# A change to a kernel

A Trainium2 kernel in raw Bass for eight cores. Each change is traced through the code before it is run; then its result is given, and at the end why.

## The inputs

From the reference program:

~~~python
kernel_name = 'mk_xattn_ffn_d4_seqx_r8_05b3f1'
~~~

The reference program's inputs, by name, type and shape, before any split over the cores:

~~~text
x: float32 [4, 256, 256]
ctx_2048: float32 [4, 256, 256]
itok_BxS_0_1023: int32 [4, 256]
itok_BxS_13_99985: int32 [4, 256]
mask_BxS2_bk0: bool [4, 256]
L0_ffn_w1: float32 [704, 256]
L0_ffn_w2: float32 [256, 704]
L0_ffn_w3: float32 [704, 256]
L1_ffn_router_w: float32 [8, 256]
L1_ffn_w1: float32 [8, 352, 256]
L1_ffn_w2: float32 [8, 256, 176]
L2_xattn_W_kvc: float32 [256, 64]
L2_xattn_W_dq: float32 [256, 96]
L2_xattn_W_uq: float32 [96, 2048]
L2_xattn_W_qr: float32 [96, 1024]
L2_xattn_W_uk: float32 [64, 2048]
L2_xattn_W_kr: float32 [64, 64]
L2_xattn_W_uv: float32 [64, 2048]
L2_xattn_W_o: float32 [2048, 256]
L2_ffn_gate_weight: float32 [32, 256]
L2_ffn_gate_up_proj: float32 [32, 192, 256]
L2_ffn_down_proj: float32 [32, 256, 96]
L3_ffn_Wq: float32 [256, 256]
L3_ffn_Wk: float32 [256, 256]
L3_ffn_Wv: float32 [256, 256]
L3_ffn_Wo: float32 [256, 256]
L3_ffn_w_ln1: float32 [256]
L3_ffn_w_ln2: float32 [256]
L3_ffn_Wr: float32 [8, 256]
L3_ffn_Wg: float32 [8, 512, 256]
L3_ffn_Wu: float32 [8, 512, 256]
L3_ffn_Wd: float32 [8, 256, 512]
~~~

## The kernel

This version passes the check below. Parts that the changes do not touch are left out, as marked.

~~~python
from contextlib import ExitStack
import numpy as np
import concourse.bass as bass
from concourse import mybir
F32 = mybir.dt.float32
BF16 = mybir.dt.bfloat16
F32R = mybir.dt.float32r
I32 = mybir.dt.int32
U8 = mybir.dt.uint8
ALU = mybir.AluOpType
ACT = mybir.ActivationFunctionType
AX = mybir.AxisListType
NCORES = 8
P = 128
B, S, D = 4, 256, 256
T = S
NT = T // P
KD = D // P
# ... lines 19 to 29 left out
SCALE2 = 1.0 / float(np.sqrt(HD2 + R2))
H3, HD3 = 16, 16
HP3 = 32
SCALE3 = 1.0 / float(np.sqrt(HD3))
VOCAB, E_TOK = 12500, 4
PAIRS = H2 // 2
QUADS = NT * H2 // 4
QUADS3 = H3 // 4
MOES = {"moe1": dict(E=8, F=176, same=False), "moe2": dict(E=32, F=96, same=False), "moe3": dict(E=4, F=256, same=True)}
first = 0
for m in MOES.values():
    m["N"] = m["E"] * m["F"] // P
# ... lines 42 to 44 left out
ORDER1 = [e * (P + REST1) + f for some in (range(P), range(P, P + REST1)) for e in range(MOES["moe1"]["E"]) for f in some]
# ... lines 46 to 78 left out
FIRST_FILLS = (("own", 0, 4), ("rope", 0, 7), ("own", 1, 5), ("own", 2, 2), ("own", 3, 3), ("rope", 1, 6))
# ... lines 80 to 94 left out
        self.eng, self.sem, self.n = eng, sem, 0
# ... lines 96 to 100 left out
def build(nc, a, out):
    ctx = ExitStack()
    with ctx:
        def sb(name, shape, dt=F32):
            return ctx.enter_context(nc.sbuf_tensor(name, shape, dt))
        sems = {}
        def sem(name):
            if name not in sems:
                sems[name] = ctx.enter_context(nc.semaphore(name))
            return sems[name]
        def arena(name, size, whole_dt=F32):
            whole = sb(name, [P, size // 4], whole_dt)
            end = [0]
            def piece(shape, dt=whole_dt, at=None):
                n = int(np.prod(shape[1:])) * mybir.dt.size(dt) // 4
# ... lines 116 to 124 left out
        ps = ctx.enter_context(nc.psum_tensor("ps", [P, 8, 512], F32))
# ... lines 126 to 147 left out
        w1T, w3T = (big([P, KD * F0]) for _ in range(2))
        w2T = big([FC0, NC0 * D])
        w1q, w3q = (big([P, KD, F0], BF16) for _ in range(2))
# ... lines 151 to 154 left out
        qs = [[big([P, 2, S], at=0 if j == 0 and p == 0 else None) for p in range(2)] for j in range(4)]
        E = [big([P, 4, S]) for _ in range(4)]
        ET = [big([P, 8, P]) for _ in range(2)]
        oT = [big([P, 8, P]) for _ in range(NT)]
        Wq3, Wk3 = (big([P, KD, H3 * HP3]) for _ in range(2))
        Wv3 = big([P, KD, D])
        Wo3 = big([P, QUADS3, D])
        wln1, wln2 = big([P, D]), big([P, D])
        v3 = big([P, NT, H3, HP3], at=0)
        kept_sg, kept_u = big([P, KEPT, T], at=16 * 1024), big([P, KEPT, T])
        rounded = arena("rounded", 41 * 1024, F32R)
        h_hi, h_lo = ([rounded([P, 2 * T]) for _ in range(2)] for _ in range(2))
        down_hi, down_lo = ([rounded([P, D]) for _ in range(DOWN_SLOTS)] for _ in range(2))
        gate_hi, gate_lo = ([rounded([P, 2 * D]) for _ in range(GATE_SLOTS)] for _ in range(2))
        absolute = rounded([P, NC0 * D], at=0)
        q_hi, q_lo = rounded([P, 4, 2, S], at=0), rounded([P, 4, 2, S])
        small = arena("small", 16 * 1024)
        xq, xqT = small([P, NT, D], BF16), small([P, KD, T], BF16)
        ctxq = small([P, KD, S], BF16)
        ctxqf = ctxq.rearrange("p k s -> p (k s)")
        sg0, h0_first = small([P, 2, F0H]), small([P, 2, F0H])
        hq = [small([P, F0], BF16) for _ in range(NT)]
        hqT = [small([FC0, NC0, P], BF16) for _ in range(NT)]
        E1, ET1 = small([P, NT, S], at=0), small([P, NT, S])
        sg4, h4 = ([small([P, T], at=0 if j == 0 and n == 0 else None) for j in range(2)] for n in range(2))
# ... lines 180 to 186 stand in the diff
        early = len(units)
        units += [raw[:, 2 * j:2 * j + 2, :].rearrange("p r n -> p (r n)") for j in range(RAW // 2)]
        before_attn3 = len(units)
        units += [big([P, UNIT], at=16 * 1024 if j == 0 else None) for j in range(4)]
        gu4_hi = [rounded([P, KD, 512], at=0 if j == 0 else None) for j in range(SPLIT4)]
        gu4_lo = [rounded([P, KD, 512]) for _ in range(SPLIT4)]
        owner = sb("owner", [P, 32], BF16)
        owners1 = sb("owners1", [P, MOES["moe1"]["E"], REST1], BF16)
        cw_parts = sb("cw_parts", [P, NT, P], BF16)
        cwT, cwT3 = sb("cwT", [P, T], BF16), sb("cwT3", [P, T], BF16)
        amc, amx = (sb(n, [P, NT * KD]) for n in ("amc", "amx"))
        ds, qs8 = (sb(n, [P, 2, NT * KD]) for n in ("ds", "qs8"))
        dsx, dsw, qsx, qsw = ds[:, 0, :], ds[:, 1, :], qs8[:, 0, :], qs8[:, 1, :]
        amc_top, amc_diag = sb("amc_top", [4, 1]), sb("amc_diag", [4, 4])
        sxw = sb("sxw", [P, NT, KD, 2])
        wsum, wmean, wscale = (sb(n, [P, 3]) for n in ("wsum", "wmean", "wscale"))
        amr, deq, qsc, gsc, usc = (sb(n, [P, NT]) for n in ("amr", "deq", "qsc", "gsc", "usc"))
        amh, qsh, dqh = (sb(n, [P, NT]) for n in ("amh", "qsh", "dqh"))
        mask_words = sb("mask_words", [P, S // 4], I32)
        mask_all = mask_words[:, :].bitcast(U8)
        maskneg = sb("maskneg", [1, S], BF16)
        valid = sb("valid", [P, 1])
        mx1, es1, rs1 = (sb(n, [P, NT]) for n in ("mx1", "es1", "rs1"))
        logit, left = (sb(n, [P, NT, 48]) for n in ("logit", "left"))
        top, pick = (sb(n, [P, NT, 8]) for n in ("top", "pick"))
# ... lines 212 to 216 left out
        prob, cw = sb("prob", [P, NT, 32]), sb("cw", [P, NT, 32])
        router1, router2, router4 = sb("router1", [P, KD, 8]), sb("router2", [P, KD, 32]), sb("router4", [P, KD, E4])
        tok, seg = sb("tok", [P, NT], I32), sb("seg", [P, NT], I32)
        tge = sb("tge", [P, E_TOK, NT])
        segf, segl = sb("segf", [P, NT]), sb("segl", [P, NT])
        Wkvc, Wdq, Wkr = sb("Wkvc", [P, KD, KVC]), sb("Wdq", [P, KD, QC]), sb("Wkr", [KVC, R2])
        absorbed = arena("absorbed", 12 * 1024)
        Aq, Aqr = absorbed([QC, H2, P]), absorbed([QC, H2, R2])
        owners2 = absorbed([P, 32, MOES["moe2"]["F"]], BF16, at=0)
        Ak, Akr = sb("Ak", [KVC, P]), sb("Akr", [KVC, P])
        Bo = sb("Bo", [P, H2 // 2, D])
        h0 = (h0_first, Bo[:, H2 // 4:, :].rearrange("p j d -> p (j d)")[:, 0:F0].rearrange("p (a b) -> p a b", a=2))
        ctx_scaled = Bo[:, 0:2, :].rearrange("p j d -> p (j d)")
        h0f = [h.rearrange("p a b -> p (a b)") for h in h0]
        kvT = sb("kvT", [KVC, S])
        kvc = sb("kvc", [P, KD, KVC])
        KT, KT_sin = sb("KT", [P, S]), tmp[:, 0:S]
        KT_hi, KT_lo = sb("KT_hi", [P, S], F32R), sb("KT_lo", [P, S], F32R)
        qcT = sb("qcT", [QC, S])
        qcos, qsin, kidx = (sb(n, [P, S]) for n in ("qcos", "qsin", "kidx"))
        kcos, ksin = xl[:, 0, :], xl[:, 1, :]
        out01 = sb("out01", [P, NT, S], BF16)
        out01t = tmp[:, S:2 * S]
        nmx, esum, ersum = (sb(n, [P, 2, 4]) for n in ("nmx", "esum", "ersum"))
# ... lines 241 to 249 stand in the diff
            g = w[:, 0:D].rearrange("p (k f) -> p k f", k=KD)
            return (g,) if MOES[name]["same"] else (g, w[:, D:2 * D].rearrange("p (k f) -> p k f", k=KD))
        def gate_width(n):
            return chunk_width(n) - D
        def weights_row(name):
            return cwT3 if name == "moe3" else cwT
        def owners(name, c):
            if name == "moe3":
                return owner[:, c // 2:c // 2 + 1].to_broadcast([P, P])
            if name == "moe1" and c < MOES["moe1"]["E"]:
                return owner[:, c:c + 1].to_broadcast([P, P])
            if name == "moe1":
                return owners1[:, :, :].rearrange("p e f -> p (e f)")[:, (c - MOES["moe1"]["E"]) * P:][:, 0:P]
            return owners2.rearrange("p e f -> p (e f)")[:, c * P:(c + 1) * P]
        def turned_cw(name):
            return bank16(CWT_BANK[name])[:, 2 * T:3 * T]
        def weighed(name, c):
            return ps[:, CB_BANKS[c // 2 % 3], c % 2 * T:(c % 2 + 1) * T]
        def residual(name, t):
            if name in ("attn1", "moe1"):
                return ps[:, 4 * (1 - t), 0:D]
            return ps[:, 7, t * D:(t + 1) * D]
        def cw_part(j, experts, n):
            return cw_parts[:, 0:n, 32 * j:32 * j + experts]
        def unit_parts(u):
            w = units[u % len(units)]
            return (w[:, 0:KD * 512].rearrange("p (k f) -> p k f", k=KD),
                    w[:, KD * 512:UNIT].rearrange("p (j d) -> p j d", j=2))
        block = ctx.enter_context(nc.Block())
        @block.sync
        def _(sp):
            def load(dst, name, sm):
                sp.dma_start(dst, a[name]).then_inc(sem(sm), 16)
            load(x[:, :, :], "x", "x_loaded")
            load(ctxT[:, :, :], "ctxT", "ctxT_loaded")
            load(ident16[:, :], "ident16", "consts_loaded")
            load(ident[:, :], "ident", "consts_loaded")
            load(w1T[:, :], "w1T", "w0_loaded0")
            load(w3T[:, :], "w3T", "w0_loaded1")
            load(w2T[:, :], "w2T", "w0_loaded2")
            sp.dma_start(mask_words[:, :], a["mask"].partition_broadcast(P).rearrange("p o t -> p (o t)")
                         ).then_inc(sem("mask_loaded"), 16)
            load(ctx_sb[:, :, :], "ctx", "ctx_loaded")
            load(tok[:, :], "tok", "tokens_loaded")
            load(seg[:, :], "seg", "tokens_loaded")
            load(WuqT, "WuqT", "query_loaded")
            load(WukT, "WukT", "query_loaded")
            for dst, n in ((WuvT, "WuvT"), (Wqr, "Wqr"), (Wkvc[:, :, :], "Wkvc"),
                           (Wdq[:, :, :], "Wdq"), (Wkr[:, :], "Wkr"), (qcos[:, :], "qcos"), (qsin[:, :], "qsin"),
                           (kcos, "kcos"), (ksin, "ksin"), (kidx[:, :], "kidx"), (Wo2, "Wo2")):
                load(dst, n, "attn2_loaded")
            load(router1[:, :, :], "router1", "routers_loaded")
# ... lines 302 to 308 stand in the diff
                    sp.wait_ge(sem("down_split"), n - RAW + 1)
                sp.dma_start(raw[:, n % RAW, 0:chunk_width(n)], a[f"{name}_w"][c]).then_inc(sem(f"raw{n % RAW}_loaded"), 16)
            for n in range(LOADED_FIRST):
                load_chunk(n)
            sp.wait_ge(sem("Aq_ready"), 2)
            sp.wait_ge(sem("Bo_ready"), 4)
            sp.wait_ge(sem("Aqr_ready"), 1)
            for dst, n in ((Wq3, "Wq3"), (Wk3, "Wk3"), (Wv3, "Wv3"), (Wo3, "Wo3")):
                load(dst, n, "attn3_loaded")
            for dst, n in ((wln1, "wln1"), (wln2, "wln2")):
                sp.dma_start(dst, a[n].partition_broadcast(P).rearrange("p o t -> p (o t)")).then_inc(sem("attn3_loaded"), 16)
            for n in range(LOADED_FIRST, CHUNKS):
                load_chunk(n)
            for u in range(UNITS):
                if u == 0:
                    sp.wait_ge(sem("attn2_y_ready"), QUADS)
                elif u == early:
                    sp.wait_ge(sem("down_split"), CHUNKS)
                elif u == before_attn3:
                    sp.wait_ge(sem("attn_o_done"), QUADS + QUADS3)
                elif u >= len(units):
                    sp.wait_ge(sem("down_done"), CHUNKS + u - len(units) + 1)
                sp.dma_start(units[u % len(units)], a["moe4_w"][u]).then_inc(sem(f"unit{u % len(units)}_loaded"), 16)
            sp.wait_ge(sem("out_ready"), 1)
            sp.dma_start(out, xn[:, 0, :]).then_inc(sem("stored"), 16)
            sp.wait_ge(sem("stored"), 16)
        @block.gpsimd
        def _(pool):
            G = nc.gpsimd
            def inverse_root(name, to=rstd, n=NT):
                pool.wait_ge(sem("var_ready"), NORM[name] + 1)
                G.tensor_tensor(to[:, 0:n], rtmp[:, 0:n], neghalf[:, 0:n], ALU.pow).then_inc(sem("rstd_ready"), 1)
            def low_gate(n):
                width = gate_width(n)
                pool.wait_ge(sem("gate_hi_made"), n + 1)
                G.tensor_tensor(gate_lo[n % GATE_SLOTS][:, 0:width], raw[:, n % RAW, 0:width],
                                gate_hi[n % GATE_SLOTS][:, 0:width].bitcast(F32), ALU.subtract).then_inc(sem("gate_split"), 1)
# ... lines 346 to 381 left out
            for n, (_, j, _) in enumerate(ACT_FILLS):
                pool.wait_ge(sem("q_own_saved"), n + 1)
                q1 = qs[j][0][KVC:P, :, :]
                G.tensor_tensor(q1, q1, qcos[KVC:P, :].unsqueeze(1).to_broadcast([P - KVC, 2, S]), ALU.mult
# ... lines 386 to 414 left out
        def _(act):
# ... lines 416 to 445 left out
            for t in range(NT):
                for k in range(KD):
                    ins = A.activation(xn[:, t, k * P:(k + 1) * P], xn[:, t, k * P:(k + 1) * P], ACT.Identity,
                                       scale=qsx[:, t * KD + k:t * KD + k + 1])
            ins.then_inc(sem("x_scaled"), 1)
            ws, wqs = (w1T, w3T, w2T), (w1q, w3q)
            def absolute_sum(j):
                rows, n = ws[j].shape
# ... lines 454 to 456 left out
                A.activation(absolute[0:rows, 0:n], ws[j], ACT.Abs, accum_out=wsum[0:rows, j:j + 1]).then_inc(sem("wsum_ready"), 1)
            def to_whole(j):
                rows = ws[j].shape[0]
                A.activation(ws[j], ws[j], ACT.Identity, bias=rounding[0:rows, 0:1], scale=wscale[0:rows, j:j + 1]
# ... lines 461 to 477 left out
            for t in range(NT):
# ... lines 479 to 482 left out
                A.activation(sg0, ps[:, b:b + 2, 0:F0H], ACT.Silu, scale=gsc[:, t:t + 1]).then_inc(sem("sg0_ready"), 1)
            def whole_h(t):
                act.wait_ge(sem("qsh_ready"), t + 1)
                A.activation(h0f[t], h0f[t], ACT.Identity, bias=rounding[:, 0:1], scale=qsh[:, t:t + 1]
# ... lines 487 to 499 left out
            for t in range(NT):
                act.wait_ge(sem("Aq_ready"), t + 1)
                some = slice(t * H2 // 2, (t + 1) * H2 // 2)
# ... lines 503 to 509 left out
            for t in range(NT):
                act.wait_ge(sem("mx1_ready"), t + 1)
                A.activation(E1[:, t, :], ps[:, t, 0:S], ACT.Exp, bias=mx1[:, t:t + 1], scale=1.0 / 16.0,
# ... lines 513 to 552 left out
            def query_hi(g):
                for hp in (2 * g, 2 * g + 1):
                    act.wait_ge(sem("q2_ready"), hp + 1)
                    if hp >= 4:
                        act.wait_ge(sem("attn_s_ready"), NT * (hp - 4) // 2 + NT)
                    A.copy(q_hi[:, hp % 4, :, :], qs[hp % 4][0]).then_inc(sem("q2_hi_ready"), 1)
            def move_turned2(p):
# ... lines 560 to 562 left out
                half = slice(1, 2) if p >= SHARE_FROM else slice(0, 2)
                A.copy(ET[p % 2][:, 4 * half.start:8, :].rearrange("p j t -> p (j t)"),
# ... lines 565 to 574 left out
            for i in range(QUADS + 3):
                if SHARE_FROM <= i - 2 < QUADS:
                    move_turned2(i - 2)
                if i < QUADS:
                    act.wait_ge(sem("attn_max_ready"), i + 1)
                    for h in range(4):
                        score = head_scores(i, h)
                        ins = A.activation(score, score, ACT.Exp, bias=nmx[:, i % 2, h:h + 1], scale=-1.0,
# ... lines 583 to 587 left out
                if 0 <= p < QUADS:
# ... lines 589 to 594 left out
                if QUADS <= i + 1 < QUADS + GATE_SLOTS:
                    if i + 1 == QUADS:
                        act.wait_ge(sem("attn_s_ready"), QUADS)
                    high_gate(MOES["moe2"]["first"] + i + 1 - QUADS)
            m2 = MOES["moe2"]
            high_down(m2["first"])
            act.wait_ge(sem("q_filled"), len(ALL_FILLS))
            A.copy(owners2, owner[:, :].unsqueeze(2).to_broadcast([P, 32, MOES["moe2"]["F"]])).then_inc(sem("owners2_made"), 1)
            save_x("moe2")
            move_xnT("moe2")
            split_xT("moe2")
            route_exp("moe2", 32)
            moe_silu("moe2")
            save_x("moe3")
            split_xT("moe3")
            moe_silu("moe3")
            def high_part4(u):
                act.wait_ge(sem(f"unit{u % len(units)}_loaded"), 16 * (u // len(units) + 1))
                if u >= SPLIT4:
                    act.wait_ge(sem("gu_ready"), CHUNKS + u - SPLIT4 + 1)
                A.copy(gu4_hi[u % SPLIT4], unit_parts(u)[0]).then_inc(sem("gu4_hi_made"), 1)
            act.wait_ge(sem("down_done"), CHUNKS)
            high_part4(0)
            high_part4(1)
            save_x("ln3", 1)
            A.copy(xl[:, 0, :], ps[:, 0, 0:D]).then_inc(sem("xl_saved"), 1)
            move_xnT("attn3")
            def move_keys(i):
                act.wait_ge(sem("attn3_q_moved"), i + 1)
                if i >= 2:
                    act.wait_ge(sem("attn_s_ready"), QUADS + i - 1)
                A.copy(k3[i % 2], ps[:, 6 + i % 2, P:P + S]).then_inc(sem("attn3_k_moved"), 1)
            def move_o3(p):
                act.wait_ge(sem("attn_o_done"), QUADS + p + 1)
                if p >= 2:
                    act.wait_ge(sem("attn3_y_ready"), p - 1)
                A.copy(o3T[p % 2], ps[:, 6, 0:P]).then_inc(sem("attn3_oT_ready"), 1)
            move_keys(0)
            high_part4(2)
            move_keys(1)
            high_part4(3)
            def exp3(i):
# ... lines 637 to 643 stand in the diff
            def move_turned3(p):
                act.wait_ge(sem("attn_e_turned"), QUADS + p + 1)
                if p >= 2:
                    act.wait_ge(sem("attn_o_done"), QUADS + p - 1)
                A.copy(ET[p % 2][:, 4:8, :].rearrange("p j t -> p (j t)"), ps[:, 5, :]).then_inc(sem("attn_et_act"), 1)
            exp3(0)
            exp3(1)
            move_keys(2)
            move_keys(3)
            for p in range(QUADS3):
                if p >= 2:
                    move_o3(p - 2)
                if p + 1 == QUADS3 - 1:
                    exp3(p + 1)
                move_turned3(p)
                if 2 <= p + 1 < QUADS3 - 1:
                    exp3(p + 1)
            move_o3(QUADS3 - 2)
            move_o3(QUADS3 - 1)
            act.wait_ge(sem("xn_ready"), XN_ALL["moe4"])
            A.copy(xl[:, 0, :], ps[:, 7, 0:D]).then_inc(sem("xl_saved"), 1)
            move_xnT("moe4", 1)
            split_xT("moe4", 1)
            route_exp("moe4", E4, 1)
            for u in range(UNITS + 1):
# ... lines 669 to 682 left out
        def _(pe):
# ... lines 684 to 690 left out
            def idle_products(name):
                bank, n = IDLE[name]
                for _ in range(n):
# ... lines 694 to 756 left out
            def query_products(heads):
                for h in heads:
# ... lines 759 to 933 left out
            for i in range(QUADS + 4):
                if i < QUADS:
# ... lines 936 to 940 left out
                    for h in range(4):
                        o = head_scores(i, h)
# ... lines 943 to 947 left out
                    ins.then_inc(sem("attn_s_ready"), 1)
# ... lines 949 to 951 left out
                if 0 <= p < QUADS:
# ... lines 953 to 959 left out
                    for h in range(4):
                        for c in range(KD):
                            j = (h % 2) * KD + c
                            ins = pe.transpose(ps[:, 4 + h // 2, j * P:(j + 1) * P], E[p % 4][:, h, c * P:(c + 1) * P],
# ... lines 964 to 966 left out
                if 0 <= p < QUADS:
                    tt = p % 2
                    pe.wait_ge(sem("attn_et_act"), p + 1)
                    if p >= SHARE_FROM:
                        pe.wait_ge(sem("attn2_et_dve"), p - SHARE_FROM + 1)
                    if p >= 1:
                        pe.wait_ge(sem("attn2_oT_ready"), p)
                    turned = ET[tt].rearrange("p (h c) t -> p h c t", c=KD)
                    for e in range(2):
                        o = ps[e * KVC:(e + 1) * KVC, 6, tt * T:(tt + 1) * T].rearrange("p (j t) -> p j t", t=P)
                        for c in range(KD):
                            ins = pe.matmul(o, kvc[:, c, :], turned[:, e::2, c, :], start=(c == 0), stop=(c == KD - 1))
                    ins.then_inc(sem("attn_o_done"), 1)
                if i == Y_FROM:
                    pe.wait_ge(sem("q_fill_read"), len(DVE_FILLS))
                    residual_first(x, NT)
                for p in range(i - 3) if i == Y_FROM else range(i - 4, i - 3):
                    if i >= Y_FROM and p < QUADS:
                        tt = p % 2
                        pe.wait_ge(sem("attn2_oT_ready"), p + 1)
                        for k in (p // 2 * 2, p // 2 * 2 + 1):
                            ins = pe.matmul(ps[:, 7, tt * D:(tt + 1) * D], oT[tt][:, k, :], Bo[:, k, :], start=False,
                                            stop=False, skip_group_check=True)
                        ins.then_inc(sem("attn2_y_ready"), 1)
            idle_products("moe2")
            turn_xn("moe2")
            router("moe2", router2, 32)
            moe_matmuls("moe2")
            idle_products("moe3")
            turn_xn("moe3")
            moe_matmuls("moe3")
            pe.wait_ge(sem("attn3_loaded"), 16 * 6)
            idle_products("attn3")
            turn_xn("attn3")
            wait_xnT("attn3")
            pe.wait_ge(sem("x_saved"), SAVED["ln3"] + 1)
            def queries_keys(i):
                if i >= 2:
                    pe.wait_ge(sem("attn3_k_moved"), i - 1)
                rows = slice(i * P, (i + 1) * P)
                bank = 6 + i % 2
                for o, w, tokens in ((ps[:, bank, 0:P], Wq3, P), (ps[:, bank, P:P + S], Wk3, S)):
                    for k in range(KD):
                        ins = pe.matmul(o, w[:, k, rows], xnT[:, k, 0:tokens], start=(k == 0), stop=(k == KD - 1))
                ins.then_inc(sem("attn3_qk_ready"), 1)
            queries_keys(0)
            queries_keys(1)
            pe.wait_ge(sem("xl_saved"), 1)
            def scores3(i):
                if i >= 2:
# ... lines 1017 to 1026 stand in the diff
                        ins = pe.matmul(ps[:, 4, t * D:(t + 1) * D], xnT[:, k, t * P:(t + 1) * P], Wv3[:, k, :],
                                        start=(k == 0), stop=(k == KD - 1))
                ins.then_inc(sem("attn3_v_ready"), 1)
            def turn_probs3(p):
                pe.wait_ge(sem("attn3_p_ready"), p + 1)
                if p == 0:
                    pe.wait_ge(sem("attn3_v_moved"), 1)
                else:
                    pe.wait_ge(sem("attn_et_act"), QUADS + p)
                    pe.wait_ge(sem("attn3_et_dve"), p)
                for h in range(4):
                    for c in range(KD):
                        j = (h % 2) * KD + c
                        ins = pe.transpose(ps[:, 4 + h // 2, j * P:(j + 1) * P], E[p % 4][:, h, c * P:(c + 1) * P], ident[:, :])
                ins.then_inc(sem("attn_e_turned"), 1)
            def outputs3(p):
                pe.wait_ge(sem("attn_et_act"), QUADS + p + 1)
                pe.wait_ge(sem("attn3_et_dve"), p + 1)
                if p == 0:
                    pe.wait_ge(sem("attn3_k_moved"), QUADS3)
                    residual_first(xl, 1)
                else:
                    pe.wait_ge(sem("attn3_oT_ready"), p)
                for h in range(4):
                    for c in range(KD):
                        ins = pe.matmul(ps[h * HP3:(h + 1) * HP3, 6, 0:P], v3[:, c, 4 * p + h, :], ET[p % 2][:, h * KD + c, :],
                                        start=(c == 0), stop=(c == KD - 1))
                ins.then_inc(sem("attn_o_done"), 1)
            def project3(p):
                pe.wait_ge(sem("attn3_oT_ready"), p + 1)
                pe.matmul(ps[:, 7, 0:D], o3T[p % 2], Wo3[:, p, :], start=False, stop=False, skip_group_check=True
                          ).then_inc(sem("attn3_y_ready"), 1)
            scores3(0)
            scores3(1)
            values3()
            queries_keys(2)
            queries_keys(3)
            for i in range(2, QUADS3 + 2):
                turn_probs3(i - 2)
                if i < QUADS3:
                    scores3(i)
                    outputs3(i - 2)
                if 3 <= i <= QUADS3:
                    project3(i - 3)
            for p in range(QUADS3 - 2, QUADS3):
                outputs3(p)
                project3(p)
            idle_products("moe4")
            turn_xn("moe4", 1)
            router("moe4", router4, E4, 1)
            def gate_up4(u):
                if u >= SLOT_BANKS4:
                    pe.wait_ge(sem("h4_made"), u - SLOT_BANKS4 + 1)
                pe.wait_ge(sem("gu4_split"), u + 1)
# ... lines 1081 to 1092 left out
            def down4(u):
                _, d = unit_parts(u)
# ... lines 1095 to 1113 left out
        def _(dve):
            ch = Chain(dve, sem("dve_steps"))
            V = nc.vector
            def norm_stats(name, src, square=False, tiles=range(NT)):
# ... lines 1118 to 1123 left out
                some = slice(tiles.start, tiles.stop)
# ... lines 1125 to 1150 left out
            def split_xT(name, tiles=NT):
                some = slice(0, tiles * P)
# ... lines 1153 to 1160 left out
            def round_fp8(dst, v, scratch):
# ... lines 1162 to 1167 left out
                return V.tensor_tensor(dst, v, scratch, ALU.subtract)
            def groups(v):
                return v.rearrange("p (g n) -> p g n", n=P)
            def spread(v):
                return v.unsqueeze(2).to_broadcast([P, NT * KD, P])
# ... lines 1173 to 1203 left out
            ch.do(V.tensor_tensor(sxw[:, :, :, :], dsx.rearrange("p (t k) -> p t k", k=KD).unsqueeze(3).to_broadcast([P, NT, KD, 2]),
                                  dsw.rearrange("p (k n) -> p k n", k=KD).unsqueeze(1).to_broadcast([P, NT, KD, 2]), ALU.mult))
# ... lines 1206 to 1246 left out
            V.tensor_copy(owners1[:, :, :], owner[:, 0:MOES["moe1"]["E"]].unsqueeze(2).to_broadcast([P, MOES["moe1"]["E"], REST1])
# ... lines 1248 to 1259 left out
            for t in range(NT):
                b = 4 * (1 - t)
                one = slice(t, t + 1)
# ... lines 1263 to 1333 left out
            def normed_cw(name, E_, miss, n):
# ... lines 1335 to 1341 left out
                spread_rt = inv_ps[:, 0:n].unsqueeze(2).to_broadcast([P, n, E_])
# ... lines 1343 to 1358 left out
            def route_top2(name, n=NT):
# ... lines 1360 to 1370 left out
                V.tensor_tensor(prob[:, 0:n, 0:E_], lg, top[:, 0:n, 0:1].to_broadcast([P, n, E_]), ALU.subtract
# ... lines 1372 to 1376 left out
            def route_threshold(name):
# ... lines 1378 to 1385 left out
                V.tensor_tensor(prob[:, :, :], lg, rt[:, :].unsqueeze(2).to_broadcast([P, NT, E_]), ALU.subtract
# ... lines 1387 to 1393 left out
                spread_rt = inv_ps.unsqueeze(2).to_broadcast([P, NT, E_])
# ... lines 1395 to 1404 left out
                ch.do(V.tensor_tensor(renorm_ps, top[:, :, :], inv_ps.unsqueeze(2).to_broadcast([P, NT, 8]), ALU.mult))
# ... lines 1406 to 1415 left out
            def moe_hidden(name):
                m = MOES[name]
                for i in range(pairs(name)):
                    n, some = PAIRED[name] + i, min(2, m["N"] - 2 * i)
                    prod = ps[:, CB_BANKS[i % 3], 0:some * T]
                    kept = slice(2 * i % KEPT, 2 * i % KEPT + some)
# ... lines 1422 to 1426 left out
                    V.tensor_tensor(prod, prod, kept_u[:, kept, :].rearrange("p c t -> p (c t)"), ALU.mult
                                    ).then_inc(sem("h_made"), 1)
                    dve.wait_ge(sem("h_made"), n + 1)
                    if i >= 2:
                        dve.wait_ge(sem("down_done"), m["first"] + 2 * i - 2)
                    V.tensor_copy(h_hi[i % 2][:, 0:some * T], prod).then_inc(sem("h_hi_ready"), 1)
                    dve.wait_ge(sem("h_hi_ready"), n + 1)
                    V.tensor_tensor(h_lo[i % 2][:, 0:some * T], prod, h_hi[i % 2][:, 0:some * T].bitcast(F32), ALU.subtract
                                    ).then_inc(sem("h_ready"), 1)
                dve.wait_ge(sem("down_done"), m["first"] + m["N"])
            layernorm("moe1", attn1_added)
            dve.wait_ge(sem("kparts_turned"), 1)
            ch.do(V.tensor_tensor(KT[:, :], ps[:, 7, 0:S], kcos, ALU.mult))
            ch.sync()
            V.tensor_tensor(KT_sin, ps[:, 7, S:2 * S], ksin, ALU.mult).then_inc(sem("kparts_ready"), 1)
            move_xnT("moe1")
            split_xT("moe1")
            route_top2("moe1")
            for t in range(NT):
                ch.do(V.tensor_scalar(out01t, kidx[:, :], segf[:, t:t + 1], None, ALU.is_gt))
                ch.sync()
                ch.do(V.scalar_tensor_tensor(out01t, kidx[:, :], segl[:, t:t + 1], out01t, ALU.is_lt, ALU.max))
                ch.sync()
                ch.do(V.tensor_scalar(out01[:, t, :], out01t, NEG, None, ALU.mult))
                ch.sync()
# ... lines 1452 to 1460 stand in the diff
                        ch.do(ins)
                ch.sync()
                ins.then_inc(sem("attn_max_ready"), 1)
            def read_rope(j, bank, hps):
                for hp in hps:
                    if hp >= 4:
                        dve.wait_ge(sem("q2_ready"), hp - 3)
                    for h in range(2):
                        rows = slice(h * R2, (h + 1) * R2)
                        ins = V.tensor_tensor(qs[hp % 4][1][KVC:P, h, :], ps[rows, bank, hp % 2 * S:(hp % 2 + 1) * S],
                                              qsin[rows, :], ALU.mult)
                        if (hp, h) != (2 * j + 1, 1):
                            ch.do(ins)
                ch.sync()
                return ins
            def read_fill2(f):
                kind, j, bank = f
                dve.wait_ge(sem("q_filled"), ALL_FILLS.index(f) + 1)
                if kind == "own":
                    if j >= 4:
                        dve.wait_ge(sem("q2_split"), j - 3)
                    ins = V.tensor_tensor(qs[j % 4][0], ps[:, bank, :].rearrange("p (h s) -> p h s", s=S),
                                          qcos[:, :].unsqueeze(1).to_broadcast([P, 2, S]), ALU.mult)
                else:
                    ins = read_rope(j, bank, (2 * j, 2 * j + 1))
# ... lines 1486 to 1493 left out
            own0, rope0, own1, _, _, rope1 = FIRST_FILLS
# ... lines 1495 to 1508 left out
            for i in range(QUADS + 2):
                if i < QUADS:
                    dve.wait_ge(sem("attn_s_ready"), i + 1)
                    masked(i, out01[:, i % 2, :], SCALE2)
                p = i - 1
                if 0 <= p < QUADS:
# ... lines 1515 to 1519 left out
                    V.tensor_tensor(E[p % 4], quad_scores(p), ersum[:, p % 2, :].unsqueeze(2).to_broadcast([P, 4, S]), ALU.mult
                                    ).then_inc(sem("attn2_p_ready"), 1)
                for f in FILLS.get(i, ()):
                    read_fill2(f)
                p = i - 2
                if SHARE_FROM <= p < QUADS:
                    dve.wait_ge(sem("attn_e_turned"), p + 1)
                    dve.wait_ge(sem("attn_o_done"), p - 1)
                    V.tensor_copy(ET[p % 2][:, 0:4, :].rearrange("p j t -> p (j t)"), ps[:, 4, :]).then_inc(sem("attn2_et_dve"), 1)
            dve.wait_ge(sem("attn2_y_ready"), QUADS)
            layernorm("moe2")
            move_xnT("moe2")
            split_xT("moe2")
            route_threshold("moe2")
            moe_hidden("moe2")
            layernorm("moe3")
            split_xT("moe3")
            moe_hidden("moe3")
            def after_moe3(t):
                return residual("ln3", t)
            norm_stats("ln3", after_moe3)
            dve.wait_ge(sem("rstd_ready"), NORM["ln3"] + 1)
            ch.do(V.tensor_tensor(rtmp[:, :], rstd[:, :], rstd[:, :], ALU.mult))
            ch.sync()
            ch.do(V.tensor_tensor(rtmp[:, :], rtmp[:, :], mv[:, :, 1], ALU.mult))
            ch.sync()
            V.tensor_scalar(rtmp[:, :], rtmp[:, :], LN_EPS, None, ALU.add).then_inc(sem("var_ready"), 1)
            for t in range(NT):
                ch.do(V.tensor_scalar(ps[:, t, 0:D], after_moe3(t), mv[:, t, 0:1], rstd[:, t:t + 1], ALU.subtract, ALU.mult))
            ch.sync()
            dve.wait_ge(sem("attn3_loaded"), 16 * 6)
            normed("attn3", lambda t: V.scalar_tensor_tensor(xn[:, t, :], ps[:, t, 0:D], rstd2[:, t:t + 1], wln1,
                                                             ALU.mult, ALU.mult))
            move_xnT("attn3")
            def move_queries(i):
# ... lines 1555 to 1576 stand in the diff
                if p >= 2:
                    dve.wait_ge(sem("attn_o_done"), QUADS + p - 1)
                V.tensor_copy(ET[p % 2][:, 0:4, :].rearrange("p j t -> p (j t)"), ps[:, 4, :]).then_inc(sem("attn3_et_dve"), 1)
            move_queries(1)
            row_max3(0)
            row_max3(1)
            dve.wait_ge(sem("attn3_v_ready"), 1)
            V.tensor_copy(v3[:, :, :, 0:HD3], ps[:, 4, :].rearrange("p (t h d) -> p t h d", t=NT, d=HD3)
                          ).then_inc(sem("attn3_v_moved"), 1)
            for p in range(QUADS3):
                if p + 1 == QUADS3 - 1:
                    row_max3(p + 1)
                probs3(p)
                if p == 0:
                    move_queries(2)
                    move_queries(3)
                elif p + 1 < QUADS3 - 1:
                    row_max3(p + 1)
                if p < QUADS3 - 2:
                    move_turned3(p)
            move_turned3(QUADS3 - 2)
            move_turned3(QUADS3 - 1)
            dve.wait_ge(sem("attn3_y_ready"), QUADS3)
            own = range(1)
            def xl_tile(t):
# ... lines 1602 to 1623 left out
def _shared(i):
    c = np.ascontiguousarray
    def inner(w):
        w = np.swapaxes(w, -1, -2)
        s = w.shape
        return c(np.swapaxes(w.reshape(*s[:-2], s[-2] // P, P, s[-1]), -3, -2))
    def chunks(g, u, d):
        side = [inner(w.reshape(-1, P, D)).reshape(-1, P, D) for w in (g, u) if w is not None]
        return c(np.concatenate(side + [np.swapaxes(d, 1, 2).reshape(-1, P, D)], 2))
    def unit_chunks(g, u, d):
        side = [inner(w.reshape(UNITS, 2 * P, D)) for w in (g, u)]
        gu = np.concatenate(side, 3).reshape(UNITS, P, -1)
        down = np.swapaxes(d, 1, 2).reshape(UNITS, 2, P, D).transpose(0, 2, 1, 3).reshape(UNITS, P, -1)
        return c(np.concatenate([gu, down], 2))
    def heads(w, h):
        return c(w.reshape(w.shape[0], h, -1).transpose(2, 1, 0))
    def padded(w):
        some = np.zeros((*w.shape[:-1], H3, HP3), w.dtype)
        some[..., :HD3] = w.reshape(*w.shape[:-1], H3, HD3)
        return c(some.reshape(*w.shape[:-1], -1))
    def rows1(w):
        return w.reshape(-1, D)[ORDER1]
    ctx, w1 = i["ctx_2048"], i["L1_ffn_w1"]
    return {
        "w1T": inner(i["L0_ffn_w1"]).reshape(P, -1), "w3T": inner(i["L0_ffn_w3"]).reshape(P, -1),
        "w2T": c(i["L0_ffn_w2"].T.reshape(NC0, FC0, D).transpose(1, 0, 2)).reshape(FC0, -1),
        "router1": inner(i["L1_ffn_router_w"]), "router2": inner(i["L2_ffn_gate_weight"]), "router4": inner(i["L3_ffn_Wr"]),
        "moe1_w": chunks(rows1(w1[:, :w1.shape[1] // 2]), rows1(w1[:, w1.shape[1] // 2:]),
                         np.swapaxes(rows1(np.swapaxes(i["L1_ffn_w2"], 1, 2)).reshape(1, -1, D), 1, 2)),
        "moe2_w": chunks(i["L2_ffn_gate_up_proj"][:, :96], i["L2_ffn_gate_up_proj"][:, 96:], i["L2_ffn_down_proj"]),
        "moe3_w": chunks(ctx, None, ctx), "moe4_w": unit_chunks(i["L3_ffn_Wg"], i["L3_ffn_Wu"], i["L3_ffn_Wd"]),
        "Wkvc": inner(i["L2_xattn_W_kvc"].T), "Wdq": inner(i["L2_xattn_W_dq"].T),
        "WuqT": heads(i["L2_xattn_W_uq"], H2), "WukT": heads(i["L2_xattn_W_uk"], H2), "WuvT": heads(i["L2_xattn_W_uv"], H2),
        "Wqr": i["L2_xattn_W_qr"].reshape(QC, H2, R2), "Wkr": i["L2_xattn_W_kr"],
        "Wo2": c(i["L2_xattn_W_o"].reshape(H2, HD2, D).transpose(1, 0, 2)),
# ... lines 1659 to 1665 stand in the diff
def _rotation(positions):
    half = R2 // 2
    inv_freq = 1.0 / 10000.0 ** (np.arange(half, dtype=np.float32) / half)
    ang = (positions.astype(np.float32)[None, :] * inv_freq[:, None]).astype(np.float32)
    cos, sin = np.ones((P, S), np.float32), np.empty((P, S), np.float32)
    cos[KVC:], sin[:] = np.tile(np.cos(ang), (2, 1)), np.tile(np.sin(ang), (4, 1))
    return cos, sin
def _own(i, core):
    c = np.ascontiguousarray
    b, half = core // HALVES, core % HALVES
    order = [half, 1 - half]
    positions = np.arange(S).reshape(HALVES, P)[order].reshape(-1)
    def tiles(v):
        return c(np.swapaxes(v.reshape(HALVES, P, *v.shape[1:])[order], 0, 1))
    qcos, qsin = _rotation(positions)
    kcos, ksin = _rotation(np.arange(S))
    ctx = i["ctx_2048"][b]
    return {
        "x": tiles(i["x"][b]), "tok": tiles(i["itok_BxS_13_99985"][b]), "seg": tiles(i["itok_BxS_0_1023"][b]),
        "ctx": c(ctx.reshape(KD, P, D).transpose(1, 0, 2)),
        "ctxT": c(ctx.T.reshape(KD, P, S).transpose(1, 0, 2)),
        "mask": c(i["mask_BxS2_bk0"][b]).reshape(1, S).view(np.int32),
        "qcos": qcos, "qsin": qsin, "kcos": kcos, "ksin": ksin,
        "causal01": (positions[None, :] > positions[:P, None]).astype(mybir.dt.np(BF16)),
    }
def kernel(**inputs):
    import concourse.bacc as bacc
    from concourse.bass_utils import run_bass_kernel_spmd
    i = {k: np.asarray(v) for k, v in inputs.items()}
    shared = _shared(i)
    maps = [{f"in_{k}": np.ascontiguousarray(v) for k, v in {**shared, **_own(i, core)}.items()} for core in range(NCORES)]
    nc = bacc.Bacc("TRN2", target_bir_lowering=False, num_devices=NCORES)
    aps = {k[3:]: nc.dram_tensor(k, v.shape, mybir.dt.from_np(v.dtype), kind="ExternalInput").ap() for k, v in maps[0].items()}
# ... lines 1699 to 1701 left out
    return np.stack([got.results[core]["out"] for core in range(NCORES)]).reshape(B, S, D)
~~~

## The check

Each version is built for the chip and then run in the instruction-level simulator with its race detector on. The run must end, and the outputs must be finite and agree with the reference within bounds. A version can fail by a data race, a semaphore race, a deadlock, NaN or inf, wrong values, a read of memory that it has not written, or a refusal by the build. The simulator fills memory that was never written with NaN and refuses most reads of bytes that still belong to an earlier tile.

## Change 1, to the kernel above

~~~diff
--- before.py
+++ after.py
@@ -180,7 +180,7 @@
         hT4 = [small([P, 2, P], at=10 * 1024 if j == 0 else None) for j in range(2)]
         o3T = [small([P, P]) for _ in range(2)]
         k3 = [small([P, S], at=0 if j == 0 else None) for j in range(2)]
-        q3 = [small([P, 4, P]) for _ in range(2)]
+        q3 = [small([P, P]) for _ in range(2)]
         raw = sb("raw", [P, RAW, 3 * D])
         UNIT = KD * 512 + 2 * D
         units = [big([P, UNIT], at=4 * 1024), big([P, UNIT]), big([P, UNIT], at=40 * 1024)]
@@ -241,9 +241,12 @@
         def quad_scores(i):
             b = 2 * (i % 2)
             return ps[:, b:b + 2, :].rearrange("p a (h s) -> p (a h) s", h=2)
+        def quad_scores3(i):
+            return ps[:, 0:4, (i % 2) * S:(i % 2 + 1) * S]
+        def head_scores3(i, h):
+            return ps[:, h, (i % 2) * S:(i % 2 + 1) * S]
         def head_scores(i, h):
             return ps[:, 2 * (i % 2) + h // 2, (h % 2) * S:(h % 2 + 1) * S]
-        own_rows = sb("own_rows", [P, 4])
         causal01 = sb("causal01", [P, S], BF16)
         es3, rs3 = sb("es3", [P, H3]), sb("rs3", [P, H3])
         def gate_parts(name, w):
@@ -302,7 +305,6 @@
             load(router2[:, :, :], "router2", "routers_loaded")
             load(router4[:, :, :], "router4", "routers_loaded")
             load(causal01[:, :], "causal01", "causal_loaded")
-            load(own_rows[:, :], "own_rows", "causal_loaded")
             def load_chunk(n):
                 name, c = chunk_moe(n)
                 if n >= RAW:
@@ -637,7 +639,7 @@
                 act.wait_ge(sem("attn_max_ready"), QUADS + i + 1)
                 for h in range(4):
                     hh = 4 * i + h
-                    score = head_scores(i, h)
+                    score = head_scores3(i, h)
                     ins = A.activation(score, score, ACT.Exp, bias=nmx[:, i % 2, h:h + 1], scale=-1.0,
                                        accum_out=es3[:, hh:hh + 1])
                 ins.then_inc(sem("attn_e_ready"), 1)
@@ -1017,10 +1019,10 @@
                     pe.wait_ge(sem("attn3_p_ready"), i - 1)
                 pe.wait_ge(sem("attn3_k_moved"), i + 1)
                 for h in range(4):
-                    o = head_scores(i, h)
-                    ins = pe.matmul(o, q3[i % 2][:, h, :], k3[i % 2], start=True, stop=True)
+                    o = head_scores3(i, h)
+                    rows = slice(h * HP3, (h + 1) * HP3)
+                    ins = pe.matmul(o, q3[i % 2][rows, :], k3[i % 2][rows, :], start=True, stop=True)
                 ins.then_inc(sem("attn_s_ready"), 1)
-            pe.wait_ge(sem("causal_loaded"), 32)
             def values3():
                 for t in range(NT):
                     for k in range(KD):
@@ -1452,9 +1454,9 @@
             moe_hidden("moe1")
             layernorm("attn2")
             move_xnT("attn2")
-            def masked(i, left_out, scale):
+            def masked(i, left_out, scale, scores=head_scores):
                 for h in range(4):
-                    score = head_scores(i, h)
+                    score = scores(i, h)
                     ins = V.tensor_tensor_reduce(out=score, in0=score, in1=left_out, scale=-scale, scalar=-3.0 * NEG, op0=ALU.add,
                                                  op1=ALU.min, accum_out=nmx[:, i % 2, h:h + 1])
                     if h < 3:
@@ -1555,22 +1557,21 @@
                 dve.wait_ge(sem("attn3_qk_ready"), i + 1)
                 if i >= 2:
                     dve.wait_ge(sem("attn_s_ready"), QUADS + i - 1)
-                V.tensor_tensor(q3[i % 2], ps[:, 6 + i % 2, 0:P].unsqueeze(1).to_broadcast([P, 4, P]),
-                                own_rows[:, :].unsqueeze(2).to_broadcast([P, 4, P]), ALU.mult).then_inc(sem("attn3_q_moved"), 1)
-            dve.wait_ge(sem("causal_loaded"), 32)
+                V.tensor_copy(q3[i % 2], ps[:, 6 + i % 2, 0:P]).then_inc(sem("attn3_q_moved"), 1)
+            dve.wait_ge(sem("causal_loaded"), 16)
             ch.do(V.tensor_scalar(causal01[:, :], causal01[:, :], NEG, None, ALU.mult))
             ch.do(V.memset(v3, 0.0))
             ch.sync()
             move_queries(0)
             def row_max3(i):
                 dve.wait_ge(sem("attn_s_ready"), QUADS + i + 1)
-                masked(i, causal01[:, :], SCALE3)
+                masked(i, causal01[:, :], SCALE3, head_scores3)
             def probs3(p):
                 heads = slice(4 * p, 4 * p + 4)
                 dve.wait_ge(sem("attn_e_ready"), QUADS + p + 1)
                 ch.do(V.reciprocal(rs3[:, heads], es3[:, heads]))
                 ch.sync()
-                V.tensor_tensor(E[p % 4], quad_scores(p), rs3[:, heads].unsqueeze(2).to_broadcast([P, 4, S]), ALU.mult
+                V.tensor_tensor(E[p % 4], quad_scores3(p), rs3[:, heads].unsqueeze(2).to_broadcast([P, 4, S]), ALU.mult
                                 ).then_inc(sem("attn3_p_ready"), 1)
             def move_turned3(p):
                 dve.wait_ge(sem("attn_e_turned"), QUADS + p + 1)
@@ -1659,7 +1660,6 @@
         "Wq3": padded(inner(i["L3_ffn_Wq"])), "Wk3": padded(inner(i["L3_ffn_Wk"])), "Wv3": inner(i["L3_ffn_Wv"]),
         "Wo3": c(padded(i["L3_ffn_Wo"]).T.reshape(QUADS3, P, D).transpose(1, 0, 2)),
         "wln1": i["L3_ffn_w_ln1"].reshape(1, D), "wln2": i["L3_ffn_w_ln2"].reshape(1, D),
-        "own_rows": np.repeat(np.eye(4, dtype=np.float32), HP3, 0),
         "ident": np.eye(P, dtype=np.float32), "ident16": np.eye(P).astype(mybir.dt.np(BF16)),
         "kidx": np.tile(np.arange(S, dtype=np.float32), (P, 1)),
     }
~~~

### Trace

1. Hunks in order.
- `q3` becomes two `[P, P]` pieces of `small` (512 bytes per partition each instead of 2 KiB).
- `quad_scores3` and `head_scores3` are new: head h in bank h, half `i % 2`. `own_rows` (SBUF) goes.
- The DMA of `own_rows` goes, so `causal_loaded` ends lower.
- ACT `exp3` works on `head_scores3`.
- PE `scores3` contracts 32 rows of `q3` and `k3` into `head_scores3`; the PE wait on `causal_loaded` >= 32 goes.
- DVE `masked` gains the parameter `scores`, default `head_scores`.
- `move_queries` becomes a `tensor_copy`, the DVE wait becomes 16, and `row_max3` and `probs3` take the new views.
- The host entry `own_rows` goes.

2. `q3` size and shape. The copy's source is `ps[:, 6 + i % 2, 0:P]`, [128, 128], and its destination is `q3[i % 2]`, [128, 128]. It is fp32, PSUM to SBUF on DVE, which is legal. The `small` pieces only shrink. `k3` is placed at 0 and `q3` follows it, so `q3[0]` starts where it did and `q3[1]` moves down into bytes that the old `q3[0]` covered. No new bytes are touched.

3. Is `own_rows` still needed for the mathematics? Formerly q was masked to head h's 32 rows and contracted over all 128 rows with k, so only rows 32h..32h+31 contributed. Now `q3[i % 2][rows, :]` is [32, 128] and `k3[i % 2][rows, :]` is [32, 256], with rows 0:32, 32:64, 64:96 and 96:128. The sums are the same. Both operands start on the same partition, one of 0/32/64/96, and each output is [128, 256] fp32, 1 KiB of one bank. The operands are legal.

4. Do row tiles share a bank? The Trainium skill's page on PSUM says that two TensorE writes from different row tiles of one tiling mode into one bank × quadrant collide. Head h always has row tile h and always has bank h, in both halves. For i = 0, h = 0..3 write banks 0, 1, 2, 3, half 0; for i = 1 the same row tiles write the same banks, half 1. No bank ever sees two row tiles of these scores, so this PE-against-PE concern is answered by the index `ps[:, h, ...]`.

5. Semaphore `causal_loaded`. The printed loads leave one, `load(causal01[:, :], "causal01", "causal_loaded")`, giving 16. DVE waits for 16, the full count. PE reads neither `causal01` nor `own_rows`, so its removed wait protected no PE operand. No stale 32 is printed anywhere.

6. Does PE still see `q3` complete? DVE increments `attn3_q_moved`, ACT's `move_keys(i)` waits for `attn3_q_moved` >= i+1 and then increments `attn3_k_moved`, and PE waits for `attn3_k_moved` >= i+1. The chain covers both operands. Rewriting `q3[0]` for i = 2 waits for `attn_s_ready` >= QUADS+1, after `scores3(0)`. The reuse is ordered.

7. First scores, banks 2 and 3. Formerly `scores3(0)` wrote banks 0 and 1; now it writes 0..3. The `ps[:, t, 0:D]` values of the norm lie in banks 0 and 1. DVE reads them for `xn` before `turn_xn("attn3")`, and ACT's copy of bank 0 is followed by `xl_saved`, which PE awaits. Bank 2 was last used by an earlier phase, and bank 3 by PE's own `idle_products("attn3")`. Bank constants such as `CB_BANKS` are left out, but the `down_done` waits come before this point. No fault is shown here.

8. Shapes in DVE and ACT. `quad_scores3(p)` is `ps[:, 0:4, half]`, [P, 4, S], matching `E[p % 4]` and the broadcast `rs3`. Head order is h = 0..3, as in `es3` and `nmx`. Attn2 calls `masked(i, out01[...], SCALE2)` and keeps `head_scores`. The values agree.

9. Byte reuse by quads. `scores3(2)` writes half 0 and waits for `attn3_p_ready` >= 1, that is, `probs3(0)` has read half 0. `scores3(3)` waits for 2. No byte is overwritten early.

10. Now banks rather than bytes. Formerly quad i held banks 2(i%2) and 2(i%2)+1, so two neighbouring quads had disjoint banks. Now every quad holds all of banks 0..3. What orders quad 0's work on bank h against quad 1's?
- PE issues `scores3(0)`, which ends with `attn_s_ready` = QUADS+1, then `scores3(1)`, whose printed wait is `attn3_k_moved` >= 2. For i = 1 no wait on DVE's row maximum exists.
- DVE after `move_queries(1)` runs `row_max3(0)`, waiting only for `attn_s_ready` >= QUADS+1. It reads and writes `ps[:, 0, 0:256]` and the same half of banks 1, 2 and 3.
- PE may be writing `ps[:, h, 256:512]` meanwhile. Nothing orders the two.

11. ACT against DVE. After `row_max3(0)`, `attn_max_ready` reaches QUADS+1 and ACT's `exp3(0)` may read and write `ps[:, 0..3, 0:256]`. DVE goes on directly to `row_max3(1)`, whose only wait is `attn_s_ready` >= QUADS+2, already satisfiable by PE alone. It reads and writes `ps[:, 0..3, 256:512]`. Both streams go through banks 0, 1, 2, 3 on all 128 partitions in the same period. ACT may be held in `high_part4(3)` before `exp3(0)`, but no semaphore makes it wait for `row_max3(1)`, nor DVE for `exp3(0)`.

12. Middle and last trips. For p = 0, `probs3(0)` on DVE waits for `attn_e_ready` >= QUADS+1 and reads half 0 of banks 0..3 while ACT's `exp3(1)` works on half 1. After `attn3_p_ready` = 1, PE's `scores3(2)` writes half 0 of the same banks, while `exp3(1)` or `probs3(1)` uses half 1. At p = 2, `probs3(2)` reads half 0 beside ACT's `exp3(3)` on half 1. Each pair is unordered.

13. Does a different column range excuse this? The PSUM page of the Trainium skill says that two engines in the same bank × quadrant collide even at disjoint columns, with wrong reads and dropped writes, and that guarding must go by bank. The neighbouring code guards so: `move_keys` waits for `attn3_q_moved` although it reads other columns of bank 6 or 7 than DVE does. The scores no longer have that guard, so the suspicion stands.

14. Weighing. The arithmetic, operands, counts and space all hold. The one fault is the loss of bank separation between neighbouring quads: first PE `scores3(1)` against DVE `row_max3(0)`, then ACT `exp3(0)` against DVE `row_max3(1)`, repeated on later trips. The missing order holds on every schedule. Nothing suggests a deadlock or a build refusal before it. The forecast is a race report for a PSUM bank conflict in banks 0..3 during attn3.

Verdict before the run: it fails with a data race (chance of passing: 6 in 100).

### Result

The version failed with a data race.

~~~text
PsumBankConflict: PSUM bank conflict (core 0): PE WRITE(ps) and the earlier DVE WRITE(ps) both use PSUM bank 0, partitions 0-31, and nothing orders them: the earlier instruction is DVE instruction #421 and engine PE is only synchronized with DVE instructions through #420.
Prior Instruction I-4073 : DVE TENSOR_TENSOR_REDUCE_ADD_MIN wait:S[attn_s_ready]>=9 out=[dt.float32@ps_set:[[4096, 128], [1, 256]], dt.float32@nmx_set:[[8, 128], [1, 1]]] in=[dt.float32@ps_set:[[4096, 128], [1, 256]], dt.bfloat16@causal01_set:[[256, 128], [1, 256]], 3000000000000000300000000000000, -0.25] isa_opcode=174 verify=True op_name=TENSOR_TENSOR_REDUCE_ADD_MIN rd1_en=True subdim=0 shape=CustomDveShape.TTSS imm2=0.0 row=1 perf_max=0 stateful=False 
Current Instruction I-2920 :  PE Matmult wait:S[attn3_k_moved]>=2 out=[dt.float32@ps_set+256:[[4096, 128], [1, 256]]] in=[dt.float32@small_set+256:[[4096, 32], [1, 256]], dt.float32@small_set+640:[[4096, 32], [1, 128]]] start_tensor_calc=True stop_tensor_calc=True tile_size=(32, 128) tile_position=(0, 0) 
~~~

## Trying a fix

Step 10 found it: at `attn3_k_moved` >= 2 PE's `scores3(1)` writes `ps` columns 256 up of bank 0, unordered after DVE #421 from `attn_s_ready` >= 9, columns 0 to 255. Quads need disjoint banks, and then two row tiles sharing a bank need a PE wait.

~~~diff
--- before.py
+++ after.py
@@ -243,7 +243,7 @@
             return ps[:, b:b + 2, :].rearrange("p a (h s) -> p (a h) s", h=2)
         def quad_scores3(i):
-            return ps[:, 0:4, (i % 2) * S:(i % 2 + 1) * S]
+            return quad_scores(i)
         def head_scores3(i, h):
-            return ps[:, h, (i % 2) * S:(i % 2 + 1) * S]
+            return head_scores(i, h)
         def head_scores(i, h):
             return ps[:, 2 * (i % 2) + h // 2, (h % 2) * S:(h % 2 + 1) * S]
@@ -1019,5 +1019,8 @@
                     pe.wait_ge(sem("attn3_p_ready"), i - 1)
                 pe.wait_ge(sem("attn3_k_moved"), i + 1)
-                for h in range(4):
+                for h in (0, 2, 1, 3):
+                    if h == 1:
+                        ins.then_inc(sem("attn2_y_ready"), 1)
+                        pe.wait_ge(sem("attn2_y_ready"), QUADS + i + 1)
                     o = head_scores3(i, h)
                     rows = slice(h * HP3, (h + 1) * HP3)
~~~

Even quads return to banks 0 and 1, odd quads to 2 and 3, so the old waits separate PE, DVE and ACT again. Heads 0 and 2 finish before heads 1 and 3 enter their banks. `attn2_y_ready` stands at `QUADS` by then and every printed increment is PE's, so its older waits stay sound and no semaphore is added. A left-out use of that count, or an order lost with `causal_loaded`, is the remaining risk. Chance of passing: 88 in 100.

The patched version passed the check.

The run confirms that separate banks for neighbouring quads remove the reported conflict; the patched version was not run on a chip. The patch cures the fault. The wait on `attn2_y_ready` between heads 0 and 2 and heads 1 and 3 was not tested alone, so its need is not proven by a run. It gives up the bank per head and part of the overlap of row tiles within a quad: heads 0 and 2 may still overlap, and so may heads 1 and 3, but the second pair waits for the first.

## Why change 1 failed

The rule comes from the message and from the Trainium skill's PSUM page: order two engines by bank × quadrant, not by address. Before the change the bank index in `head_scores`, `2 * (i % 2) + h // 2`, kept neighbouring quads apart without a semaphore. That page measures such overlaps as collisions with status 1004 and lost or wrong data, so a chip can be harmed when the two coincide (not run).

The trace in hindsight. The forecast before the run of the change was right, and step 10 decided it. Step 12 is false in part: "Each pair is unordered" does not hold for `scores3(2)` beside `exp3(1)`. `scores3(2)` waits for `attn3_k_moved` >= 3, which ACT's `move_keys(2)` raises, and ACT issues `move_keys(2)` after `exp3(1)`. The other pairs of that step are unordered: `probs3(0)` beside `exp3(1)`, `scores3(2)` beside `probs3(1)`, and `probs3(2)` beside `exp3(3)`. Step 7 rested on left-out `CB_BANKS`. The ACT against DVE race of step 11 was not reported; the patched version separates those banks too. Step 4 holds for the layout of the change, but the bank per head that keeps row tiles apart is also what makes the quads share banks.

To carry over. When PSUM tiles that alternate between iterations are laid out anew, check that iterations in flight on different engines still use different banks or quadrants, or that a semaphore orders them; disjoint column halves of one bank do not separate them.
